# A change to a kernel

A Trainium2 kernel in raw Bass. Each change is traced through the code before it is run; then its result is given, and at the end why.

## The inputs

From the reference program:

~~~python
kernel_name = 'mk_perceiver_d1_seqx_r2_e82a37'
~~~

The reference program's inputs, by name, type and shape:

~~~text
x: float32 [2, 128, 512]
ctx_1024: float32 [2, 2048, 512]
L0_xattn_Wq: float32 [512, 512]
L0_xattn_bq: float32 [512]
L0_xattn_Wkv: float32 [512, 1024]
L0_xattn_bkv: float32 [1024]
L0_xattn_Wo: float32 [512, 512]
L0_xattn_bo: float32 [512]
L0_attn_Wq: float32 [512, 512]
L0_attn_Wk: float32 [512, 512]
L0_attn_Wv: float32 [512, 512]
L0_attn_Wo: float32 [512, 512]
L0_attn_bo: float32 [512]
L0_ffn_weight: float32 [512, 512]
L0_ffn_bias: float32 [512]
~~~

## The kernel

This version passes the check below. Parts that the changes do not touch are left out, as marked.

~~~python
import numpy as np
import concourse.bass as bass
from concourse import mybir
from contextlib import ExitStack
F32 = mybir.dt.float32
F32R = mybir.dt.float32r
I32 = mybir.dt.int32
ALU = mybir.AluOpType
ACT = mybir.ActivationFunctionType
AX = mybir.AxisListType
P = 128
B, TQ, E = 2, 128, 512
TK = 2048
H, D = 16, 32
C = E // P
HG = P // D
UK = 512
UT = UK // P
PAIRS = TK // UK
UNITS = B * PAIRS
SLOTS = UT * C
QSCALE = float(D) ** -0.5
LN_EPS = 1e-5
LH = 4
GG = C - 1
HALF = 64
GW = GG * P
NEG = -3.0e38
QB = 32
FP6_MAX = 7.5
ROUND = 1.5 * 2.0 ** 20
PIECES = {0: ("K", 0), 1: None, 2: ("V", 0), 3: None,
          4: ("T", 0), 5: ("K", 1), 6: ("V", 1), 7: None, 8: ("T", 1), 9: ("K", 2),
          10: ("V", 2), 11: ("T", 2), 12: ("K", 3), 13: ("V", 3), 14: ("T", 3), 15: None}
PER_UNIT = 12
HI_PER_UNIT = 12
PRO_PIECES = 16
PRO_HI = 16
def pieces_of(pieces, first_slot, last_slot, done):
    number, split = done
    out = {}
    for s in range(first_slot, last_slot):
        if pieces.get(s):
            kind, index = pieces[s]
            out[s] = (kind, index, number, split)
            number += 1
            split += {"T": 1, "K": 2, "V": 0}[kind]
    return out
HEAD = pieces_of(PIECES, 0, C, (0, 0))
REST = pieces_of(PIECES, C, SLOTS, (2, 2))
T_END = REST[14][2] + 1
LAST_REST = pieces_of({s: p for s, p in PIECES.items() if p and p[0] != "T" and p not in (("V", 2), ("V", 3))},
                      C, SLOTS, (2, 2))
LAST_PIECES = 2 + len(LAST_REST)
LAST_UNIT = pieces_of({0: ("V", 2), 2: ("V", 3)}, 0, SLOTS, (LAST_PIECES - PER_UNIT, 0))
ALL_PIECES = PRO_PIECES + PER_UNIT * (UNITS - 2) + LAST_PIECES + len(LAST_UNIT)
QUANT_SLOTS = [(0, s) for s in (4, 5, 7, 8, 9, 11, 12, 14)] + [(1, s) for s in (2, 3, 4, 5, 7)]
LAST_QUANT_SLOTS = [(UNITS - 2, s) for s in (4, 5, 7, 8, 8, 9, 11, 11, 12, 12, 14, 15, 15)]
QUANT_STEPS = len(QUANT_SLOTS)
FIRST_QUANT = 5
FFN_STEPS = FIRST_QUANT + QUANT_STEPS
FFN_LEAD = 8
WEIGHT_T_SLOTS = {4: 0, 8: 1, 9: 2, 11: 3}
WEIGHT_T_OUT_SLOTS = {5: 0, 9: 1, 10: 2, 12: 3}
OUT_SLOT, ADD_SLOT, NORM_SLOT, NORM_T_OUT_SLOT = 4, 7, 9, 11
CROSS_SLOTS, NORM_T_SLOT, LOCAL_SLOT, GLOBAL_SLOT = (5, 6), 10, 13, 15
def at(u, per_unit, base):
    return base if u is None else u * (2 * per_unit) + base
def q_part(q, rows, j):
    cols = slice((j % 2) * TQ, (j % 2 + 1) * TQ)
    return q[rows, :, :, j // 2, cols].rearrange("p b m q -> p (b m) q")
def q_pair(q, rows, pair):
    return q[rows, :, :, pair].rearrange("p b m n -> p (b m) n")
def flat3(a):
    return a.rearrange("p a b -> p (a b)")
def flat5(t):
    return t[:].rearrange("p a b c d -> p (a b c d)").bitcast(F32)
TAIL_SIGNALS = (
    "out_rows",
    "cross_proj",
# ... lines 81 to 103 left out
    "dots",
    "dots_masked",
    "dots_exp",
    "dots_soft",
# ... lines 108 to 122 left out
def perceiver_block(nc, x, ctx_in, xWq, xbq, xWkv, xbkv, xWo, xbo, aWq, aWk, aWv, aWo, abo, fW, fb, out):
    cx = ExitStack()
    with cx:
        def sb(name, shape, dt=F32):
            return cx.enter_context(nc.sbuf_tensor(name, shape, dt))
        def pb(name):
            return cx.enter_context(nc.psum_tensor(name, [P, 512], F32))
        def sem(name):
            return cx.enter_context(nc.semaphore(name))
        raw = sb("raw", [P, UT, E])
        ctxT_hi = sb("ctxT_hi", [P, 2, C, UK], F32R)
        ctxT_lo = sb("ctxT_lo", [P, 2, C, UK], F32R)
        kT = sb("kT", [P, 2, C, 2, UK], F32R)
        v = sb("v", [P, 2, UT, E])
        vn = sb("vn", [P, 2, E])
        ex = sb("ex", [P, 2, H, TQ])
# ... lines 139 to 144 left out
        bias_rows = sb("bias_rows", [P, 4, E])
        ident = sb("ident", [P, P])
        causal = sb("causal", [P, P])
        blocks = sb("blocks", [P, P])
# ... lines 149 to 159 left out
        with ExitStack() as until_projected:
            wkv_hi, wkv_lo = (
                until_projected.enter_context(nc.sbuf_tensor(name, [P, C, 2 * E], F32R)) for name in ("wkv_hi", "wkv_lo"))
        over_wkv = sb("over_wkv", [P, 4, C, E])
        def flat(t):
            return t.rearrange("p a b c -> p (a b c)") if len(t.shape) == 4 else t.rearrange("p a b -> p (a b)")
        wkv_raw = flat(ex[:]).rearrange("p (c n) -> p c n", c=C)
        wq = v[:, 1]
        xnT = flat(vn[:]).rearrange("p (c b q) -> p c b q", c=C, b=B)
        qs = outT
        wo = raw
        aWq_sb, aWk_sb, aWv_sb, aWo_sb = (over_wkv[:, n] for n in range(4))
        wdT = v[:, 0]
        normT = outT
        fw_f, v_f, vn_f = flat(fw[:]), flat(v[:, 1]), flat(vn[:])
        ex_f = ex[:].rearrange("p t h q -> p (t h q)")
        gq, gq_e, gk_e, gk = (v_f[:, n * GW:(n + 1) * GW] for n in range(4))
        gqT = v_f[:, 4 * GW:5 * GW].rearrange("p (m n) -> p m n", m=GG)
        dots_sb = ex_f[:, 0:1024].rearrange("p (b j k) -> p b j k", j=LH, b=B)
        dotsT = ex_f[:, 1024:2048].rearrange("p (b j k) -> p b j k", j=LH, b=B)
        attnT = ex_f[:, 2048:3072].rearrange("p (m b q) -> p m b q", m=C, b=B)
        kvm = ex_f[:, 3072:3072 + B * GW].rearrange("p (b m n) -> p b m n", b=B, m=GG)
        gv = vn_f[:, 0:GG * (P + 1)].rearrange("p (m n) -> p m n", m=GG)
        lq, lk, lv = (xn[:, :, n * P:(n + 1) * P] for n in range(3))
        score = [pb(f"score{m}") for m in range(C)]
        proj = [pb(f"proj{n}") for n in range(2)]
        att = [pb(f"att{b}") for b in range(B)]
        first_T = [proj[0], proj[1], score[2], score[3]]
        cross_bank = [att[0], score[0]]
        normT_bank = [att[0], score[0]]
        local_bank = [att[0], score[0]]
        gq_bank, gk_bank, gv_bank = proj[0], proj[1], att[0]
        dots_bank = [score[1], score[2], score[3], att[1]]
        gqT_bank = score[0]
        dotsT_bank = [score[1], score[2]]
        kv_bank = [score[3], att[1]]
        glob_bank, loc_bank = att[0], proj[1]
        self_bank = [score[0], proj[0]]
        quantT_bank = [score[1], score[2]]
        ffn_bank = [score[3], att[1]]
        x_loaded, wq_loaded, ctx_loaded, cols_loaded, wo_loaded = (
            sem(n) for n in ("x_loaded", "wq_loaded", "ctx_loaded", "cols_loaded", "wo_loaded"))
        wkv_loaded = [sem(f"wkv_loaded{n}") for n in range(2)]
        rows_loaded = sem("rows_loaded")
        fw_loaded = sem("fw_loaded")
        aw_loaded = {n: sem(f"aw{n}_loaded") for n in "qkvo"}
        consts = sem("consts")
        q_zero = sem("q_zero")
# ... lines 208 to 221 left out
        hi = sem("hi")
        drained = sem("drained")
        scored = sem("scored")
        maxed = sem("maxed")
# ... lines 226 to 228 left out
        mixed = sem("mixed")
# ... lines 230 to 232 left out
        done = {n: sem(n) for n in TAIL_SIGNALS}
        ctx_rows = ctx_in.rearrange("b (i p t) e -> i b p t e", p=P, t=UT)
        def weight(w):
            return w.rearrange("(c p) n -> p c n", p=P)
        block = cx.enter_context(nc.Block())
        @block.sync
        def _(sp):
# ... lines 240 to 256 left out
            sp.wait_ge(piece, PRO_PIECES + PER_UNIT * (UNITS - 3) + T_END)
            sp.dma_start(wo[:], weight(xWo)).then_inc(wo_loaded, 16)
            sp.wait_ge(piece, ALL_PIECES)
            for n, w, place in zip("qkvo", (aWq, aWk, aWv, aWo), (aWq_sb, aWk_sb, aWv_sb, aWo_sb)):
# ... lines 261 to 266 left out
        def _(pool):
            nc.gpsimd.memset(ident[:], 0.0).then_inc(consts, 1)
            nc.gpsimd.memset(minus_half[:], -0.5).then_inc(consts, 1)
            nc.gpsimd.memset(causal[:], 0.0).then_inc(consts, 1)
            nc.gpsimd.memset(blocks[:], 1.0).then_inc(consts, 1)
            pool.wait_ge(consts, 4)
            nc.gpsimd.affine_select(out=ident[:], in_=ident[:], compare_op=ALU.not_equal, fill=1.0, base=0,
                                    pattern=[[-1, P]], channel_multiplier=1).then_inc(consts, 1)
            nc.gpsimd.memset(flat5(q_hi), 0.0).then_inc(q_zero, 1)
# ... lines 276 to 285 left out
            def add_bias(n, b):
                nc.gpsimd.tensor_tensor(xt[:, b], xt[:, b], bias_rows[:, n], ALU.add).then_inc(done["bias_added"], 1)
            def power(b):
                nc.gpsimd.tensor_tensor(rstd[:, b:b + 1], var_eps[:, b:b + 1], minus_half[:, b:b + 1], ALU.pow
                                        ).then_inc(done["rstd_tail"], 1)
            def scale(b, t, count):
                pool.wait_ge(summed, count)
                nc.gpsimd.tensor_tensor(
                    vn[:, t % 2].rearrange("p (h d) -> p h d", h=H), v[:, b, t].rearrange("p (h d) -> p h d", h=H),
                    rsums[:, t % 2].unsqueeze(2).to_broadcast([P, H, D]), ALU.mult).then_inc(scaled, 1)
# ... lines 296 to 299 left out
            with pool.Fori(0, PAIRS - 1) as i:
                for b in range(B):
                    for t in range(UT):
                        scale(b, t, i * (2 * UT) + (UT * b + t + 1))
            for t in range(UT):
                scale(0, t, UT * (UNITS - 2) + t + 1)
            scale(1, 0, UT * (UNITS - 1) + 1)
            pool.wait_ge(done["var_ready"], 1)
            power(0)
            for t in (1, 2):
                scale(1, t, UT * (UNITS - 1) + t + 1)
            pool.wait_ge(done["norm_ready"], 1)
            add_bias(2, 0)
            pool.wait_ge(mixed, B + UT * UNITS)
            nc.gpsimd.memset(gv[:, :, P:P + 1], 1.0).then_inc(done["attn_zero"], 1)
            nc.gpsimd.memset(attnT[:, 1:, :, 0:HALF], 0.0).then_inc(done["attn_zero"], 1)
# ... lines 316 to 326 left out
        def _(act):
            act.dma_start(wkv_raw[:, :, 0:E], weight(xWkv)[:, :, 0:E]).then_inc(wkv_loaded[0], 16)
            act.dma_start(bq_col[:], xbq.rearrange("(m p) -> p m", p=P), allow_slow_non_contiguous=True
                          ).then_inc(cols_loaded, 16)
            act.dma_start(bk_col[:], xbkv[0:E].rearrange("(m p) -> p m", p=P), allow_slow_non_contiguous=True
                          ).then_inc(cols_loaded, 16)
            act.dma_start(wkv_raw[:, :, E:], weight(xWkv)[:, :, E:]).then_inc(wkv_loaded[1], 16)
            def split_weight(n):
                act.wait_ge(wkv_loaded[n // C], 16)
                cols = slice(n * P, (n + 1) * P)
                nc.scalar.activation(wkv_hi[:, :, cols], wkv_raw[:, :, cols], ACT.Copy).then_inc(w_hi, 1)
            def split_T(c, par, bank, count):
                act.wait_ge(piece, count)
                nc.scalar.activation(ctxT_hi[:, par, c], bank[:], ACT.Copy).then_inc(hi, 1)
            def split_K(m, par, bank, count):
                act.wait_ge(piece, count)
                for pair in range(2):
                    rows = slice(pair * 2 * D, (pair + 1) * 2 * D)
                    nc.scalar.activation(kT[rows, par, m, pair], bank[rows], ACT.Identity,
                                         bias=bk_col[rows, m:m + 1]).then_inc(hi, 1)
            for c in range(C):
                split_T(c, 0, first_T[c], c + 1)
            for n in range(C):
                split_weight(n)
            act.wait_ge(cols_loaded, 32)
            split_K(0, 0, proj[0], C + 1)
            for b in range(B):
                act.wait_ge(xT_done, b + 1)
                nc.scalar.activation(xnT[:, :, b], score[b][:].rearrange("p (c q) -> p c q", c=C),
                                     ACT.Copy).then_inc(xT_out, 1)
            for m in range(1, C):
                split_K(m, 0, proj[m % 2], C + m + 1)
            for n in range(C, 2 * C):
                split_weight(n)
            act.wait_ge(bq_ready, 1)
            for m in range(C):
                act.wait_ge(q_done, 2 * (m // 2) + 2)
                nc.scalar.activation(qs[:, :, m], score[2 + m // 2][:, (m % 2) * 256:(m % 2) * 256 + 256]
                                     .rearrange("p (b q) -> p b q", b=B), ACT.Identity,
                                     bias=bq_col[:, m:m + 1], scale=QSCALE).then_inc(q_out, 1)
            for c in range(C):
                split_T(c, 1, proj[c % 2], 2 * C + c + 1)
            act.wait_ge(q_out, C)
            act.wait_ge(q_zero, 2)
            for j in range(HG):
                rows = slice(D * j, D * j + D)
                nc.scalar.activation(q_part(q_hi, rows, j), qs[rows].rearrange("p b m q -> p (b m) q"), ACT.Copy
                                     ).then_inc(q_split, 1)
            act.wait_ge(q_split, HG)
            nc.scalar.activation(q_pair(q_hi, slice(2 * D, P), 0), q_pair(q_hi, slice(0, 2 * D), 0).bitcast(F32),
                                 ACT.Copy).then_inc(q_copied, 1)
            def attention(u, uc, b, slots, pieces):
                for s in slots:
                    t, m = divmod(s, C)
                    act.wait_ge(maxed, at(u, SLOTS, SLOTS * uc + s + 1))
                    if m == 0 and not (u is None and uc == 0 and t == 0):
                        act.wait_ge(mixed, at(u, UT, B + UT * uc + t - 1))
                    for j in range(HG):
                        h = HG * m + j
                        ins = nc.scalar.activation(ex[:, t % 2, h], score[m][:, j * TQ:(j + 1) * TQ], ACT.Exp,
                                                   bias=negmax[:, m, j:j + 1], accum_out=sums[:, t % 2, h:h + 1])
                    ins.then_inc(exped, 1)
                    if s in pieces and pieces[s][0] != "V":
                        kind, c, number, _ = pieces[s]
                        split = split_K if kind == "K" else split_T
                        split(c, 1 - b if kind == "K" else b, proj[number % 2],
                              at(u, PER_UNIT, PRO_PIECES + PER_UNIT * uc + number + 1))
                    if u is None and uc == UNITS - 1:
                        if s in WEIGHT_T_OUT_SLOTS:
                            r = WEIGHT_T_OUT_SLOTS[s]
                            act.wait_ge(done["w_T"], r + 1)
                            if r == 0:
                                act.wait_ge(scaled, UT * (UNITS - 1))
                            nc.scalar.activation(wdT[:, :, r * P:(r + 1) * P],
                                                 proj[r % 2][:].rearrange("p (c o) -> p c o", c=C),
                                                 ACT.Copy).then_inc(done["w_T_out"], 1)
            def local_out(b):
                act.wait_ge(done["local_done"], b + 1)
                nc.scalar.activation(lq[:, b], local_bank[b][:, 0:P], ACT.Copy, scale=QSCALE
                                     ).then_inc(done["local_out"], 1)
                nc.scalar.activation(xn[:, b, P:3 * P], local_bank[b][:, P:3 * P], ACT.Copy
                                     ).then_inc(done["local_out"], 1)
# ... lines 409 to 416 left out
            def local_exp(b):
                act.wait_ge(done["dots_masked"], b + 1)
                for j in range(LH):
                    g = LH * b + j
                    ins = nc.scalar.activation(dots_sb[:, b, j], dots_sb[:, b, j], ACT.Exp,
                                               bias=small[:, 4, g:g + 1], accum_out=small[:, 5, g:g + 1])
                ins.then_inc(done["dots_exp"], 1)
            def dots_T_out(b):
                act.wait_ge(done["dots_T"], b + 1)
                nc.scalar.activation(dotsT[:, b].rearrange("p j k -> p (j k)"), dotsT_bank[b][:], ACT.Copy
                                     ).then_inc(done["dots_T_out"], 1)
# ... lines 428 to 447 left out
            for b in range(B):
                act.wait_ge(done["quant_T"], b + 1)
                nc.scalar.activation(flat3(normT[:, b]), quantT_bank[b][:], ACT.Copy).then_inc(done["quant_T_out"], 1)
        @block.tensor
        def _(pe):
            def transposed(c, par, bank, raw_wait):
                if c == 0:
                    pe.wait_ge(ctx_loaded, raw_wait)
                for t in range(UT):
                    ins = nc.tensor.transpose(bank[:, t * P:(t + 1) * P], raw[:, t, c * P:(c + 1) * P], ident[:])
                ins.then_inc(piece, 1)
            def keys(m, par, bank, last_chunk=None):
                for c in range(C):
                    if last_chunk is not None and c == C - 1:
                        pe.wait_ge(drained, last_chunk)
                    w = slice(m * P, (m + 1) * P)
                    nc.tensor.matmul(proj[bank][:], wkv_hi[:, c, w], ctxT_hi[:, par, c], start=c == 0, stop=False)
                    nc.tensor.matmul(proj[bank][:], wkv_hi[:, c, w], ctxT_lo[:, par, c], start=False, stop=False)
                    ins = nc.tensor.matmul(proj[bank][:], wkv_lo[:, c, w], ctxT_hi[:, par, c],
                                           start=False, stop=c == C - 1)
                ins.then_inc(piece, 1)
            def values(t, par, bank):
                for c in range(C):
                    k = slice(t * P, (t + 1) * P)
                    nc.tensor.matmul(proj[bank][:], ctxT_hi[:, par, c, k], wkv_hi[:, c, E:], start=c == 0, stop=False)
                    nc.tensor.matmul(proj[bank][:], ctxT_hi[:, par, c, k], wkv_lo[:, c, E:], start=False, stop=False)
                    ins = nc.tensor.matmul(proj[bank][:], ctxT_lo[:, par, c, k], wkv_hi[:, c, E:],
                                           start=False, stop=c == C - 1)
                ins.then_inc(piece, 1)
            pe.wait_ge(consts, 5)
            for c in range(C):
                transposed(c, 0, first_T[c], 16)
            pe.wait_ge(drained, C)
            def first_keys(m):
                pe.wait_ge(w_ready, m + 1)
                pe.wait_ge(drained, C + m - 1)
                keys(m, 0, m % 2)
            first_keys(0)
            for b in range(B):
                pe.wait_ge(xn_ready, b + 1)
                for c in range(C):
                    ins = nc.tensor.transpose(score[b][:, c * P:(c + 1) * P], xn[:, b, c * P:(c + 1) * P], ident[:])
                ins.then_inc(xT_done, 1)
            for m in range(1, C):
                first_keys(m)
            pe.wait_ge(xT_out, B)
            pe.wait_ge(wq_loaded, 16)
            for m in range(C):
                for c in range(C):
                    ins = nc.tensor.matmul(score[2 + m // 2][:, (m % 2) * 256:(m % 2) * 256 + 256],
                                           wq[:, c, m * P:(m + 1) * P], xnT[:, c].rearrange("p b q -> p (b q)"),
                                           start=c == 0, stop=c == C - 1)
                ins.then_inc(q_done, 1)
            for n in range(2 * C, 3 * C):
                pe.wait_ge(drained, n - 1)
                transposed(n - 2 * C, 1, proj[n % 2], 32)
            pe.wait_ge(w_ready, 2 * C)
            for n in range(3 * C, 4 * C):
                pe.wait_ge(drained, n - 1)
                values(n - 3 * C, 0, n % 2)
            pe.wait_ge(q_ready, HG + 1)
            pe.wait_ge(q_copied, 1)
            pe.wait_ge(mixed, B)
            def mix(b, t, count):
                pe.wait_ge(scaled, count)
                for m in range(C):
                    for j in range(HG):
                        h = HG * m + j
                        ins = nc.tensor.matmul(att[b][D * j:D * j + D, m * TQ:(m + 1) * TQ],
                                               vn[:, t % 2, h * D:(h + 1) * D], ex[:, t % 2, h],
                                               start=False, stop=True, skip_group_check=True)
                ins.then_inc(mixed, 1)
            def attention(u, uc, b, slots, pieces):
                ahead = b if uc == UNITS - 1 else 1 - b
                for s in slots:
                    t, m = divmod(s, C)
                    if s >= C or not (u is None and uc == 0):
                        pe.wait_ge(exped, at(u, SLOTS, SLOTS * uc + s - C + 1))
                    k = slice(t * P, (t + 1) * P)
                    for pair in range(2):
                        heads = score[m][:, pair * 2 * TQ:(pair + 1) * 2 * TQ]
                        nc.tensor.matmul(heads, kT[:, b, m, pair, k], q_hi[:, b, m, pair], start=True, stop=False)
                        ins = nc.tensor.matmul(heads, kT[:, b, m, pair, k], q_lo[:, b, m, pair],
                                               start=False, stop=True)
                    ins.then_inc(scored, 1)
                    if s in pieces:
                        kind, c, number, _ = pieces[s]
                        pe.wait_ge(drained, at(u, PER_UNIT, PRO_PIECES + PER_UNIT * uc + number - 1))
                        if kind == "K":
                            keys(c, 1 - b, number % 2,
                                 None if c else at(u, PER_UNIT, PRO_PIECES + PER_UNIT * uc))
                        elif kind == "V":
                            values(c, ahead, number % 2)
                        else:
                            transposed(c, b, proj[number % 2], at(u, 16, 16 * (uc + 3)))
                    if m == C - 1 and not (u is None and uc == 0 and t == 0):
                        before = (t - 1) % UT
                        mix(b if t else 1 - b, before, at(u, UT, UT * uc + t))
                    if u is None and uc == UNITS - 1:
                        beside_last_unit(s)
            def beside_last_unit(s):
                if s in WEIGHT_T_SLOTS:
                    r = WEIGHT_T_SLOTS[s]
                    pe.wait_ge(done["w_quant"], C)
                    pe.wait_ge(drained, ALL_PIECES)
                    if r >= 2:
                        pe.wait_ge(done["w_T_out"], r - 1)
                    for c in range(C):
                        ins = nc.tensor.transpose(proj[r % 2][:, c * P:(c + 1) * P],
                                                  fw[:, r, c * P:(c + 1) * P], ident[:])
                    ins.then_inc(done["w_T"], 1)
                if s in CROSS_SLOTS:
# ... lines 560 to 570 left out
            def cross(b, groups):
                pe.wait_ge(wo_loaded, 16)
                pe.wait_ge(done["out_rows"], b + 1)
                for m in groups:
                    ins = nc.tensor.matmul(cross_bank[b][:], outT[:, b, m], wo[:, m], start=m == 0, stop=m == C - 1)
                if m == C - 1:
                    ins.then_inc(done["cross_proj"], 1)
            def transpose_rows(b):
                pe.wait_ge(done["norm_ready"], b + 1)
                for c in range(C):
                    ins = nc.tensor.transpose(normT_bank[b][:, c * P:(c + 1) * P], xn[:, b, c * P:(c + 1) * P], ident[:])
                ins.then_inc(done["norm_T"], 1)
            def local(b):
                pe.wait_ge(done["norm_T_out"], b + 1)
                for n, w in enumerate((aWq_sb, aWk_sb, aWv_sb)):
                    for c in range(C):
                        tokens, dims = normT[:, b, c], w[:, c, 0:P]
                        lhsT, rhs = (tokens, dims) if n == 2 else (dims, tokens)
                        ins = nc.tensor.matmul(local_bank[b][:, n * P:(n + 1) * P], lhsT, rhs,
                                               start=c == 0, stop=c == C - 1)
                ins.then_inc(done["local_done"], 1)
            def global_part(b, bank, half, w, signal):
                for c in range(C):
                    ins = nc.tensor.matmul(bank[b * HALF:(b + 1) * HALF, 0:GW],
                                           normT[:, b, c, half * HALF:(half + 1) * HALF], w[:, c, P:],
                                           start=c == 0, stop=c == C - 1)
                ins.then_inc(done[signal], 1)
            attention(None, 0, 0, range(0, C), HEAD)
            with pe.Fori(0, PAIRS - 1) as i:
                attention(i, 0, 0, range(C, SLOTS), REST)
                attention(i, 1, 1, range(0, C), HEAD)
                attention(i, 1, 1, range(C, SLOTS), REST)
                attention(i, 2, 0, range(0, C), HEAD)
            attention(None, UNITS - 2, 0, range(C, SLOTS), LAST_REST)
            attention(None, UNITS - 1, 1, range(0, SLOTS), LAST_UNIT)
            mix(1, UT - 1, UT * UNITS)
            def dots(b):
                pe.wait_ge(done["local_out"], 2 * b + 2)
                for j in range(LH):
                    ins = nc.tensor.matmul(dots_bank[j][:, b * TQ:(b + 1) * TQ], lq[D * j:D * j + D, b],
                                           lk[D * j:D * j + D, b], start=True, stop=True)
                ins.then_inc(done["dots"], 1)
            def transpose_dots(b):
                pe.wait_ge(done["dots_soft"], b + 1)
                pe.wait_ge(done["dots_masked"], B)
                for j in range(LH):
                    ins = nc.tensor.transpose(dotsT_bank[b][:, j * P:(j + 1) * P], dots_sb[:, b, j], ident[:])
                ins.then_inc(done["dots_T"], 1)
            def keep_clock(n):
                pe.wait_ge(done["dots_masked"], B)
                for _ in range(n):
                    nc.tensor.matmul(dots_bank[1][:], ident[:], wo[:, 0], start=True, stop=True)
            cross(1, range(C))
            dots(0)
            pe.wait_ge(done["w_T_out"], C)
            global_part(0, gk_bank, 0, aWk_sb, "gk_done")
            transpose_rows(1)
            local(1)
            global_part(1, gq_bank, 1, aWq_sb, "gq_done")
            dots(1)
            global_part(1, gk_bank, 0, aWk_sb, "gk_done")
            for b in range(B):
                global_part(b, gv_bank, 0, aWv_sb, "gv_done")
            pe.wait_ge(done["gq_soft"], 1)
            for m in range(GG):
                ins = nc.tensor.transpose(gqT_bank[:, m * P:(m + 1) * P], gq_e[:, m * P:(m + 1) * P], ident[:])
            ins.then_inc(done["gq_T"], 1)
            transpose_dots(0)
            pe.wait_ge(done["gk_ready"], 1)
            pe.wait_ge(done["gv_out"], 1)
            for b in range(B):
                rows = slice(HALF * b, HALF * (b + 1))
                for m in range(GG):
                    ins = nc.tensor.matmul(kv_bank[b][:, m * (P + 1):(m + 1) * (P + 1)],
                                           gk[rows, m * P:(m + 1) * P], gv[rows, m], start=True, stop=True)
                ins.then_inc(done["kv_done"], 1)
            transpose_dots(1)
            pe.wait_ge(done["gq_T_out"], 1)
            for b in range(B):
                pe.wait_ge(done["kv_ready"], b + 1)
                for m in range(GG):
                    n = B * m + b
                    ins = nc.tensor.matmul(glob_bank[:, n * HALF:(n + 1) * HALF], kvm[:, b, m],
                                           gqT[:, m, b * HALF:(b + 1) * HALF], start=True, stop=True)
            ins.then_inc(done["glob_done"], 1)
            pe.wait_ge(done["dots_T_out"], B)
            for b in range(B):
                for j in range(LH):
                    ins = nc.tensor.matmul(loc_bank[D * j:D * j + D, b * TQ:(b + 1) * TQ], lv[:, b, D * j:D * j + D],
                                           dotsT[:, b, j], start=True, stop=True)
            ins.then_inc(done["loc_done"], 1)
            pe.wait_ge(done["glob_out"], 1)
            pe.wait_ge(done["attn_zero"], 2)
            pe.wait_ge(aw_loaded["o"], 16)
            for b in range(B):
                for m in (1, 2, 3, 0):
                    if m == 0:
                        pe.wait_ge(done["loc_out"], 1)
                    ins = nc.tensor.matmul(self_bank[b][:], attnT[:, m, b], aWo_sb[:, m], start=m == 1, stop=m == 0)
                ins.then_inc(done["self_proj"], 1)
            for b in range(B):
                if b:
                    keep_clock(3)
                pe.wait_ge(done["quantised"], b + 1)
                for c in range(C):
                    ins = nc.tensor.transpose(quantT_bank[b][:, c * P:(c + 1) * P], xn[:, b, c * P:(c + 1) * P], ident[:])
                ins.then_inc(done["quant_T"], 1)
                pe.wait_ge(done["quant_T_out"], b + 1)
                for c in range(C):
                    ins = nc.tensor.matmul(ffn_bank[b][:], normT[:, b, c], wdT[:, c], start=c == 0, stop=c == C - 1)
                ins.then_inc(done["ffn_done"], 1)
        @block.vector
        def _(dve):
            steps = [0]
            def link(ins):
                steps[0] += 1
                ins.then_inc(dve_step, 1)
                dve.wait_ge(dve_step, steps[0])
            def variance(b):
                link(nc.vector.bn_stats(stats[:, b], xt[:, b]))
                link(nc.vector.bn_aggr(mv[:, b], stats[:, b]))
                return nc.vector.tensor_scalar(var_eps[:, b:b + 1], mv[:, b, 1:2], LN_EPS, None, ALU.add)
            def normalise(b):
                return nc.vector.tensor_scalar(xn[:, b], xt[:, b], mv[:, b, 0:1], rstd[:, b:b + 1],
                                               ALU.subtract, ALU.mult)
            def residual(b, bank, bias_count):
                dve.wait_ge(done["bias_added"], bias_count)
                link(nc.vector.tensor_tensor(xt[:, b], bank[:], xt[:, b], ALU.add))
                variance(b).then_inc(done["var_ready"], 1)
            def quantise(step, src, y, p2, t, amax, rscale, scale):
                nb = src.shape[1] // QB
                V = nc.vector
                def by_block(a):
                    return a.rearrange("p (n k) -> p n k", k=QB)
                def wide(s):
                    return s.unsqueeze(2).to_broadcast([P, nb, QB])
                return {
                    0: lambda: V.tensor_reduce(amax, by_block(src), AX.X, ALU.max, apply_absolute_value=True),
                    1: lambda: V.tensor_scalar(scale, amax, 1.0 / FP6_MAX, 1e-30, ALU.mult, ALU.max),
                    2: lambda: V.reciprocal(rscale, scale),
# ... lines 711 to 722 left out
            for b in range(B):
                nc.vector.memset(att[b][:], 0.0).then_inc(mixed, 1)
            def low_weight(n):
                cols = slice(n * P, (n + 1) * P)
                dve.wait_ge(w_hi, n + 1)
                nc.vector.tensor_tensor(wkv_lo[:, :, cols], wkv_raw[:, :, cols], wkv_hi[:, :, cols].bitcast(F32),
                                        ALU.subtract).then_inc(w_ready, 1)
            def drain_T(c, par, bank, hi_count):
                dve.wait_ge(hi, hi_count)
                nc.vector.tensor_tensor(ctxT_lo[:, par, c], bank[:], ctxT_hi[:, par, c].bitcast(F32),
                                        ALU.subtract).then_inc(drained, 1)
            def drain_K(m, par, bank, hi_count):
                for pair in range(2):
                    dve.wait_ge(hi, hi_count + pair)
                    rows = slice(pair * 2 * D, (pair + 1) * 2 * D)
                    others = slice((1 - pair) * 2 * D, (2 - pair) * 2 * D)
                    ins = nc.vector.scalar_tensor_tensor(
                        kT[others, par, m, pair], bank[rows], bk_col[rows, m:m + 1],
                        kT[rows, par, m, pair].bitcast(F32), ALU.add, ALU.subtract)
                ins.then_inc(drained, 1)
            def drain_V(t, par, bank, count):
                dve.wait_ge(piece, count)
                nc.vector.tensor_tensor(v[:, par, t], bank[:], bias_rows[:, 0], ALU.add).then_inc(drained, 1)
            for c in range(C):
                drain_T(c, 0, first_T[c], c + 1)
            low_weight(0)
            dve.wait_ge(x_loaded, 16)
            for b in range(B):
                variance(b).then_inc(var_first, 1)
            dve.wait_ge(rstd_first, 1)
            for b in range(B):
                normalise(b).then_inc(xn_ready, 1)
            for n in range(1, C):
                low_weight(n)
            dve.wait_ge(cols_loaded, 32)
            nc.vector.tensor_scalar(bq_col[:], bq_col[:], QSCALE, None, ALU.mult).then_inc(bq_ready, 1)
            for m in range(C):
                drain_K(m, 0, proj[m % 2], C + 2 * m + 1)
            for n in range(C, 2 * C):
                low_weight(n)
            for c in range(C):
                drain_T(c, 1, proj[c % 2], 3 * C + c + 1)
            dve.wait_ge(rows_loaded, 16 * 4)
            dve.wait_ge(q_done, C)
            for j in range(HG):
                rows = slice(D * j, D * j + D)
                dve.wait_ge(q_split, j + 1)
                nc.vector.tensor_tensor(q_part(q_lo, rows, j), qs[rows].rearrange("p b m q -> p (b m) q"),
                                        q_part(q_hi, rows, j).bitcast(F32), ALU.subtract).then_inc(q_ready, 1)
                if j:
                    drain_V(j - 1, 0, proj[(j - 1) % 2], 3 * C + j)
            nc.vector.tensor_copy(q_pair(q_hi, slice(0, 2 * D), 1), q_pair(q_hi, slice(2 * D, P), 1).bitcast(F32)
                                  ).then_inc(q_ready, 1)
            drain_V(UT - 1, 0, proj[(UT - 1) % 2], 4 * C)
            def attention(u, uc, b, slots, pieces):
                ahead = b if uc == UNITS - 1 else 1 - b
                for s in slots:
                    t, m = divmod(s, C)
                    dve.wait_ge(scored, at(u, SLOTS, SLOTS * uc + s + 1))
                    nc.vector.tensor_reduce(negmax[:, m], score[m][:].rearrange("p (j q) -> p j q", j=HG), AX.X,
                                            ALU.max, negate=True).then_inc(maxed, 1)
                    if m == 1 and not (u is None and uc == 0 and t == 0):
                        dve.wait_ge(exped, at(u, SLOTS, SLOTS * uc + s - 1))
                        nc.vector.reciprocal(rsums[:, (t - 1) % 2], sums[:, (t - 1) % 2]).then_inc(summed, 1)
                    if s - 1 in slots and s - 1 in pieces:
                        kind, c, number, split = pieces[s - 1]
                        if kind == "V":
                            drain_V(c, ahead, proj[number % 2], at(u, PER_UNIT, PRO_PIECES + PER_UNIT * uc + number + 1))
                        else:
                            drain = drain_K if kind == "K" else drain_T
                            drain(c, 1 - b if kind == "K" else b, proj[number % 2],
                                  at(u, HI_PER_UNIT, PRO_HI + HI_PER_UNIT * uc + split + 1))
                    quant_slots = LAST_QUANT_SLOTS if u is None else QUANT_SLOTS
                    for step in range(QUANT_STEPS):
                        if quant_slots[step] == (uc, s):
# ... lines 798 to 800 left out
            def quantise_weight(u, step):
                links = QUANT_STEPS - 1
                if step == 0:
                    dve.wait_ge(fw_loaded, 16)
                else:
                    dve.wait_ge(quant_step, links * (C - 1) + step if u is None else u * links + step)
                row = fw[:, C - 1] if u is None else fw[:, bass.ds(u, 1)].rearrange("p o e -> p (o e)")
                quantise(step, row, xn[:, 0], xn[:, 1], flat3(outT[:, 1]), *(small[:, n, 0:16] for n in range(3))
                         ).then_inc(quant_step if step < links else done["w_quant"], 1)
            def rows_out(b):
                dve.wait_ge(mixed, B + UT * (UNITS - 1 + b))
                nc.vector.tensor_copy(flat3(outT[:, b]), att[b][:]).then_inc(done["out_rows"], 1)
            def norm_T_out(b):
                dve.wait_ge(done["norm_T"], b + 1)
                nc.vector.tensor_copy(flat3(normT[:, b]), normT_bank[b][:]).then_inc(done["norm_T_out"], 1)
            def beside_last_unit(s):
                if s == OUT_SLOT:
                    rows_out(0)
                if s == ADD_SLOT:
                    dve.wait_ge(done["cross_proj"], 1)
                    residual(0, cross_bank[0], B)
                if s == NORM_SLOT:
                    dve.wait_ge(done["rstd_tail"], 1)
                    normalise(0).then_inc(done["norm_ready"], 1)
                if s == NORM_T_OUT_SLOT:
                    norm_T_out(0)
# ... lines 827 to 835 left out
            link(nc.vector.reciprocal(rsums[:, 1], sums[:, 1]))
            dve.wait_ge(scaled, UT * UNITS - 1)
            dve.wait_ge(mixed, B + UT * UNITS - 2)
            nc.vector.tensor_tensor(
                vn[:, 1].rearrange("p (h d) -> p h d", h=H), v[:, 1, UT - 1].rearrange("p (h d) -> p h d", h=H),
                rsums[:, 1].unsqueeze(2).to_broadcast([P, H, D]), ALU.mult).then_inc(scaled, 1)
            def mask_dots(b):
                dve.wait_ge(done["dots"], b + 1)
                for j in range(LH):
                    ins = nc.vector.tensor_tensor(dots_sb[:, b, j], dots_bank[j][:, b * TQ:(b + 1) * TQ], causal[:],
                                                  ALU.add)
                link(ins)
                if b == 0:
                    norm_T_out(1)
                nc.vector.tensor_reduce(small[:, 4, LH * b:LH * b + LH], dots_sb[:, b], AX.X, ALU.max, negate=True
                                        ).then_inc(done["dots_masked"], 1)
            def soften_dots(b):
                dve.wait_ge(done["dots_exp"], b + 1)
                g = slice(LH * b, LH * b + LH)
                link(nc.vector.reciprocal(small[:, 7, g], small[:, 5, g]))
                nc.vector.tensor_tensor(dots_sb[:, b], dots_sb[:, b], small[:, 7, g].unsqueeze(2).to_broadcast([P, LH, TQ]),
                                        ALU.mult).then_inc(done["dots_soft"], 1)
# ... lines 858 to 866 left out
            def by_head(a):
                return a.rearrange("p (h d) -> p h d", d=D)
            def over_dims(a):
                return a.unsqueeze(2).to_broadcast([P, GW // D, D])
# ... lines 871 to 898 left out
            def ffn_step(b, n):
                V = nc.vector
                cols = slice(b * E, (b + 1) * E)
                if n == 0:
                    dve.wait_ge(done["self_proj"], b + 1)
                    dve.wait_ge(done["bias_added"], B + B)
                    ins = V.tensor_tensor(xt[:, b], self_bank[b][:], xt[:, b], ALU.add)
                else:
                    dve.wait_ge(rows_step[b], n)
                    if n == 1:
# ... lines 909 to 913 left out
                    elif n == 4:
                        dve.wait_ge(done["rstd_tail"], B + b + 1)
                        ins = normalise(b)
                    else:
                        ins = quantise(n - FIRST_QUANT, xn[:, b], fw_f[:, cols], fw_f[:, B * E:][:, cols], vn_f[:, cols],
                                       *(small[:, k, 16 * b:16 * b + 16] for k in range(3)))
                ins.then_inc(rows_step[b] if n < FFN_STEPS - 1 else done["quantised"], 1)
            for n in range(FFN_STEPS + FFN_LEAD):
                if n < FFN_STEPS:
# ... lines 923 to 929 left out
_INS = ["x", "ctx_1024", "L0_xattn_Wq", "L0_xattn_bq", "L0_xattn_Wkv", "L0_xattn_bkv", "L0_xattn_Wo", "L0_xattn_bo",
        "L0_attn_Wq", "L0_attn_Wk", "L0_attn_Wv", "L0_attn_Wo", "L0_attn_bo", "L0_ffn_weight", "L0_ffn_bias"]
def kernel(**inputs):
# ... lines 933 to 938 left out
    for name in _INS:
        a = _np.ascontiguousarray(inputs[name])
        arrays[f"in_{name}"] = a
        args.append(nc.dram_tensor(f"in_{name}", a.shape, _mybir.dt.from_np(a.dtype), kind="ExternalInput").ap())
    args.append(nc.dram_tensor("result", (2, 128, 512), _mybir.dt.float32, kind="ExternalOutput").ap())
# ... lines 944 to 946 left out
~~~

## The check

Each version is built for the chip and then run in the instruction-level simulator with its race detector on. The run must end, and the outputs must be finite and agree with the reference within bounds. A version can fail by a data race, a semaphore race, a deadlock, NaN or inf, wrong values, a read of memory that it has not written, or a refusal by the build. The simulator fills memory that was never written with NaN and refuses most reads of bytes that still belong to an earlier tile.

## Change 1, to the kernel above

~~~diff
--- before.py
+++ after.py
@@ -57,6 +57,7 @@
 QUANT_SLOTS = [(0, s) for s in (4, 5, 7, 8, 9, 11, 12, 14)] + [(1, s) for s in (2, 3, 4, 5, 7)]
 LAST_QUANT_SLOTS = [(UNITS - 2, s) for s in (4, 5, 7, 8, 8, 9, 11, 11, 12, 12, 14, 15, 15)]
 QUANT_STEPS = len(QUANT_SLOTS)
+WARM_UP = 10
 FIRST_QUANT = 5
 FFN_STEPS = FIRST_QUANT + QUANT_STEPS
 FFN_LEAD = 8
@@ -184,6 +185,7 @@
         score = [pb(f"score{m}") for m in range(C)]
         proj = [pb(f"proj{n}") for n in range(2)]
         att = [pb(f"att{b}") for b in range(B)]
+        second_T = [proj[0], proj[1], score[0], score[1]]
         first_T = [proj[0], proj[1], score[2], score[3]]
         cross_bank = [att[0], score[0]]
         normT_bank = [att[0], score[0]]
@@ -346,7 +348,9 @@
                                          bias=bk_col[rows, m:m + 1]).then_inc(hi, 1)
             for c in range(C):
                 split_T(c, 0, first_T[c], c + 1)
-            for n in range(C):
+                if c == 1:
+                    split_weight(0)
+            for n in range(1, C):
                 split_weight(n)
             act.wait_ge(cols_loaded, 32)
             split_K(0, 0, proj[0], C + 1)
@@ -365,7 +369,7 @@
                                      .rearrange("p (b q) -> p b q", b=B), ACT.Identity,
                                      bias=bq_col[:, m:m + 1], scale=QSCALE).then_inc(q_out, 1)
             for c in range(C):
-                split_T(c, 1, proj[c % 2], 2 * C + c + 1)
+                split_T(c, 1, second_T[c], 2 * C + c + 1)
             act.wait_ge(q_out, C)
             act.wait_ge(q_zero, 2)
             for j in range(HG):
@@ -474,14 +478,20 @@
                     ins = nc.tensor.matmul(proj[bank][:], ctxT_lo[:, par, c, k], wkv_hi[:, c, E:],
                                            start=False, stop=c == C - 1)
                 ins.then_inc(piece, 1)
+            def keep_clock(n, bank, rhs):
+                for _ in range(n):
+                    nc.tensor.matmul(bank[:, 0:rhs.shape[1]], ident[:], rhs, start=True, stop=True)
             pe.wait_ge(consts, 5)
+            keep_clock(WARM_UP, score[1], ident[:])
             for c in range(C):
                 transposed(c, 0, first_T[c], 16)
-            pe.wait_ge(drained, C)
             def first_keys(m):
                 pe.wait_ge(w_ready, m + 1)
-                pe.wait_ge(drained, C + m - 1)
-                keys(m, 0, m % 2)
+                if m == 0:
+                    pe.wait_ge(drained, C - 1)
+                else:
+                    pe.wait_ge(drained, C + m - 1)
+                keys(m, 0, m % 2, None if m else C)
             first_keys(0)
             for b in range(B):
                 pe.wait_ge(xn_ready, b + 1)
@@ -498,13 +508,14 @@
                                            wq[:, c, m * P:(m + 1) * P], xnT[:, c].rearrange("p b q -> p (b q)"),
                                            start=c == 0, stop=c == C - 1)
                 ins.then_inc(q_done, 1)
-            for n in range(2 * C, 3 * C):
-                pe.wait_ge(drained, n - 1)
-                transposed(n - 2 * C, 1, proj[n % 2], 32)
+            for c in range(C):
+                if c < 2:
+                    pe.wait_ge(drained, 2 * C + c - 1)
+                transposed(c, 1, second_T[c], 32)
             pe.wait_ge(w_ready, 2 * C)
-            for n in range(3 * C, 4 * C):
-                pe.wait_ge(drained, n - 1)
-                values(n - 3 * C, 0, n % 2)
+            for t in range(UT):
+                pe.wait_ge(drained, 2 * C + t + 1 if t < 2 else 3 * C + t - 1)
+                values(t, 0, t % 2)
             pe.wait_ge(q_ready, HG + 1)
             pe.wait_ge(q_copied, 1)
             pe.wait_ge(mixed, B)
@@ -616,10 +627,6 @@
                 for j in range(LH):
                     ins = nc.tensor.transpose(dotsT_bank[b][:, j * P:(j + 1) * P], dots_sb[:, b, j], ident[:])
                 ins.then_inc(done["dots_T"], 1)
-            def keep_clock(n):
-                pe.wait_ge(done["dots_masked"], B)
-                for _ in range(n):
-                    nc.tensor.matmul(dots_bank[1][:], ident[:], wo[:, 0], start=True, stop=True)
             cross(1, range(C))
             dots(0)
             pe.wait_ge(done["w_T_out"], C)
@@ -644,7 +651,9 @@
                     ins = nc.tensor.matmul(kv_bank[b][:, m * (P + 1):(m + 1) * (P + 1)],
                                            gk[rows, m * P:(m + 1) * P], gv[rows, m], start=True, stop=True)
                 ins.then_inc(done["kv_done"], 1)
+            keep_clock(1, att[0], wo[:, 0])
             transpose_dots(1)
+            keep_clock(1, att[0], wo[:, 0])
             pe.wait_ge(done["gq_T_out"], 1)
             for b in range(B):
                 pe.wait_ge(done["kv_ready"], b + 1)
@@ -669,8 +678,7 @@
                     ins = nc.tensor.matmul(self_bank[b][:], attnT[:, m, b], aWo_sb[:, m], start=m == 1, stop=m == 0)
                 ins.then_inc(done["self_proj"], 1)
             for b in range(B):
-                if b:
-                    keep_clock(3)
+                keep_clock((8, 0)[b], att[0], wo[:, 0])
                 pe.wait_ge(done["quantised"], b + 1)
                 for c in range(C):
                     ins = nc.tensor.transpose(quantT_bank[b][:, c * P:(c + 1) * P], xn[:, b, c * P:(c + 1) * P], ident[:])
@@ -745,7 +753,8 @@
                 nc.vector.tensor_tensor(v[:, par, t], bank[:], bias_rows[:, 0], ALU.add).then_inc(drained, 1)
             for c in range(C):
                 drain_T(c, 0, first_T[c], c + 1)
-            low_weight(0)
+                if c == 1:
+                    low_weight(0)
             dve.wait_ge(x_loaded, 16)
             for b in range(B):
                 variance(b).then_inc(var_first, 1)
@@ -761,7 +770,7 @@
             for n in range(C, 2 * C):
                 low_weight(n)
             for c in range(C):
-                drain_T(c, 1, proj[c % 2], 3 * C + c + 1)
+                drain_T(c, 1, second_T[c], 3 * C + c + 1)
             dve.wait_ge(rows_loaded, 16 * 4)
             dve.wait_ge(q_done, C)
             for j in range(HG):
~~~

### Trace

1. The diff in order.
 - Constant `WARM_UP = 10`.
 - List `second_T = [proj[0], proj[1], score[0], score[1]]`.
 - ACT: `split_weight(0)` moves between `split_T` 1 and 2; the remaining loop starts at 1.
 - ACT: the second-unit `split_T` reads `second_T[c]`.
 - PE: `keep_clock(n, bank, rhs)` is redefined earlier without a wait; ten warm-up matmuls go into `score[1]`.
 - PE: `pe.wait_ge(drained, C)` is removed; `first_keys(0)` waits for C-1, then for C at its last chunk.
 - PE: second transposes go to `second_T`, with waits only for c<2; the `values` waits are renumbered.
 - PE tail: the old `keep_clock` with its `dots_masked` wait goes; new calls write `att[0]` around `transpose_dots(1)` and eight times before the first quantised transpose.
 - DVE: `low_weight(0)` moves after `drain_T` 1; the second `drain_T` reads `second_T[c]`.

2. Names and shapes. `keep_clock` is defined in the PE function before its first call, and the old inner definition is gone. `bank[:, 0:rhs.shape[1]]` is 128 columns for `ident[:]` and 512 for `wo[:, 0]`, since `wo = raw` is [P, UT, E]. Each fits one 2 KiB bank. The operands are fp32 in SBUF and the output is fp32 in PSUM, legal for TensorE. `(8, 0)[b]` gives 0 for b=1, so no matmul there.

3. Warm-up. Is `ident` written? `pe.wait_ge(consts, 5)` stands directly before the call and is the same wait that guards the transposes which read `ident`. The next write to `score[1]` is the xT transpose for b=1, also on PE; the Trainium skill states that matmuls start and complete in program order. ACT reads `score[1]` only after `xT_done` reaches 2. Closed.

4. Could the reordered ACT and DVE streams deadlock? ACT runs T0, T1, weight 0, T2, T3. `split_weight(0)` waits for `wkv_loaded[0]`, a DMA issued at the start of ACT's own queue. DVE runs T0, T1, `low_weight(0)` (waits `w_hi` 1), T2, T3. The four transposes on PE wait for consts and `ctx_loaded` alone. No cycle. The counts hold: `split_weight` increments `w_hi`, not `hi`, so `drain_T` c still needs `hi` c+1; `low_weight` increments `w_ready`, so `drained` still ends at 4.

5. `first_keys(0)`: `w_ready` 1, `drained` 3. Its first matmul overwrites `proj[0]`; the readers are `split_T` 0 and `drain_T` 0, both finished at `drained` 1, because the drain waits for `hi` 1. Chunks 0, 1, 2 read `ctxT_hi` and `ctxT_lo`, complete at `drained` 3. Chunk 3 meets `pe.wait_ge(drained, last_chunk)` with last_chunk = C = 4, so chunk 3 of both is written. `w_ready` 1 means `wkv_lo` for columns 0:128 exists, and `low_weight(0)` itself waited for `w_hi` 1. DVE's T3 needs nothing that `keys(0)` supplies, so the mid-loop wait can be met.

6. What else leaned on the removed wait at C? The q matmuls write `score[2]` and `score[3]`, formerly `first_T` 2 and 3. PE has already passed `drained` 4 inside `keys(0)`. `first_keys(1)` waits for 4, which covers `proj[1]`; m=2 waits for 5, which is `drain_K(0)`; m=3 waits for 6. All banks are free.

7. Second transposes, `piece` 9 to 12. c=0 waits for `drained` 2C-1 = 7: `proj[0]` was last used by keys 2, whose drain is the seventh. c=1 waits for 8: keys 3 in `proj[1]`. Are `score[0]` and `score[1]` free for c=2, 3 without a wait? Their last readers are the `xnT` copies on ACT, and `pe.wait_ge(xT_out, B)` precedes the q matmuls. `ctx_loaded` 32 is waited for at c=0. ACT's `split_T` c waits for `piece` 9+c; DVE's drain waits for `hi` 13+c, and `hi` before it is 4 + 2*4 = 12. Both read the same `second_T[c]` that PE wrote, and the drain follows the split, so the two engines do not meet in one bank.

8. Are values' targets free? t=0 waits for `drained` 9 (drain of second T 0 out of `proj[0]`), t=1 for 10 (`proj[1]`), t=2 for 13 (`drain_V` 0, after 8 + 4), t=3 for 14. On the DVE side `drain_V(j-1)` waits for `piece` 12+j, so 13 is values 0. DVE reaches `drain_V(0)` at j=1 after `q_split` 2; ACT reaches that after its second splits and `q_zero`, none of which needs values. No cycle.

9. Slot 0 of the first attention overwrites `score[0]` with no `exped` wait. Are `split_T` 2 and `drain_T` 2 of the second unit done with it? `values(2)` waited for `drained` 13, which passes 11 and 12, the drains of `score[0]` and `score[1]`; those drains waited for the ACT splits. `score[2]` and `score[3]`, read for `qs`, are covered by `q_ready` 5 through `q_split`, which follows ACT's `q_out` wait. Closed. `PRO_PIECES` 16 and `PRO_HI` 16 are still met: 4+4+4+4 and 4+8+4.

10. Tail, first two clock matmuls into `att[0]`. It was `gv_bank`. PE passed `pe.wait_ge(done["gv_out"], 1)` before the kv matmuls, and those read `gv` of both batches, so that count must cover the whole evacuation; the lines of that copy are left out. Earlier readers of `att[0]` (rows_out, residual, norm_T_out, local_out of batch 0) precede `dots(0)`'s `local_out` 2. Does stale data remain for `glob_bank = att[0]`? Each global matmul has `start=True`; six pieces of 64 columns overwrite columns 0:384, and `glob_done` marks the last. Columns beyond are unused as attnT has GG = 3 chunks. PE order keeps the clock matmuls ahead.

11. The eight later ones. PE waited for `glob_out` 1 before self-projection, whose `attnT[:, 1:]` operands come from `glob_bank`. The printed later PE writes and bank assignments give `att[0]` no further use: `self_bank` is `score[0]`, `proj[0]`; `quantT_bank` is `score[1]`, `score[2]`; `ffn_bank` is `score[3]`, `att[1]`. `wo` was awaited by `cross` through `wo_loaded`, and the earlier code still read it later, at b=1.

12. The lost `dots_masked` wait: it guarded writes into `dots_bank[1]`, no longer made. `transpose_dots` still waits for `dots_masked` B before overwriting `score[1]`, and the quantised transposes follow `dots_T_out` B. Nothing else hung on it.

13. Partly left out: attention, beside_last_unit, ffn_step, kernel, quantise; also the `sync` loads, which count `piece`, whose order and totals stay the same. No fault was found. The riskiest new access is the second-unit T2 transpose into `score[0]` and its reuse by slot 0; `pe.wait_ge(xT_out, B)` closes the front and the `values` wait for `drained` 3C+1 closes the back. The forecast is that the check passes.

Verdict before the run: it passes the check (chance of passing: 91 in 100).

### Result

The version passed the check.

## Why change 1 passed

A near version failed with a data race:

~~~text
PsumBankConflict: PSUM bank conflict (core 0): PE WRITE(att0) and the earlier DVE WRITE(att0) both use PSUM bank 6, partitions 0-31, and nothing orders them: the earlier instruction is DVE instruction #1 and engine PE is only synchronized with DVE instructions through #0.
Prior Instruction I-2311 : DVE Memset out=[dt.float32@att0_set:[[512, 128], [1, 512]]] mode=Const constant=0  update:S[mixed]++1
Current Instruction I-832 :  PE Matmult wait:S[consts]>=5 out=[dt.float32@att0_set:[[512, 128], [1, 128]]] in=[dt.float32@ident_set:[[128, 128], [1, 128]], dt.float32@ident_set:[[128, 128], [1, 128]]] start_tensor_calc=True stop_tensor_calc=True tile_size=(128, 128) tile_position=(0, 0) 
~~~

From that version to this one:

~~~diff
--- before.py
+++ after.py
@@ -479,9 +479,9 @@
                                            start=False, stop=c == C - 1)
                 ins.then_inc(piece, 1)
-            def keep_clock(n, rhs):
+            def keep_clock(n, bank, rhs):
                 for _ in range(n):
-                    nc.tensor.matmul(att[0][:, 0:rhs.shape[1]], ident[:], rhs, start=True, stop=True)
+                    nc.tensor.matmul(bank[:, 0:rhs.shape[1]], ident[:], rhs, start=True, stop=True)
             pe.wait_ge(consts, 5)
-            keep_clock(WARM_UP, ident[:])
+            keep_clock(WARM_UP, score[1], ident[:])
             for c in range(C):
                 transposed(c, 0, first_T[c], 16)
@@ -652,7 +652,7 @@
                                            gk[rows, m * P:(m + 1) * P], gv[rows, m], start=True, stop=True)
                 ins.then_inc(done["kv_done"], 1)
-            keep_clock(1, wo[:, 0])
+            keep_clock(1, att[0], wo[:, 0])
             transpose_dots(1)
-            keep_clock(1, wo[:, 0])
+            keep_clock(1, att[0], wo[:, 0])
             pe.wait_ge(done["gq_T_out"], 1)
             for b in range(B):
@@ -679,5 +679,5 @@
                 ins.then_inc(done["self_proj"], 1)
             for b in range(B):
-                keep_clock((8, 0)[b], wo[:, 0])
+                keep_clock((8, 0)[b], att[0], wo[:, 0])
                 pe.wait_ge(done["quantised"], b + 1)
                 for c in range(C):
~~~

The place that could most easily break is the warm-up, because it is the first PE work and waits only for `consts` to reach 5, which Pool alone raises. At that moment DVE may still be running `nc.vector.memset(att[b][:], 0.0).then_inc(mixed, 1)`, and PE has passed no wait on DVE; its first wait on `mixed` itself, `pe.wait_ge(mixed, B)`, comes after the values.

The line that keeps it right is `keep_clock(WARM_UP, score[1], ident[:])`. In the printed lines, no other engine touches `score[1]` before the xT transpose. PE itself makes that next write, and ACT copies `score[1]` out only after `xT_done` reaches 2.

The near version's `keep_clock` was fixed to `att[0]`. Its message pairs PE instruction I-832, waiting on `S[consts]>=5`, with DVE Memset I-2311 on `att0`, bank 6, with nothing ordering them.

The deciding rule is in the message and in the Trainium skill's PSUM page: a TensorE write and a VectorE write on one bank and quadrant must be ordered, whatever the addresses.

The other moved accesses hold too: `pe.wait_ge(xT_out, B)` frees `score[0]` and `score[1]` for the second transposes, and the `values` wait for `drained` 13 covers their drains, counts 11 and 12, before attention reuses them. The simulator pass says nothing about the chip.

The trace in hindsight. Step 3 decided the warm-up: it checked `ident` and the next users of `score[1]`. It did not mention the DVE memsets of `att`, the hazard the near version met; steps 7 to 9 close the bank reuse with correct counts.

Step 10 is false where it says "attnT has GG = 3 chunks". `attnT` is built with `m=C`, so it has 4; the three chunks `attnT[:, 1:]` are the ones its step 11 links to `glob_bank`. The figure of 384 columns is right.

Step 10 rested on left-out lines for what `gv_out` 1 covers, and step 11 for `glob_out` 1. The pass settles in the simulator that the later `att[0]` matmuls meet no unordered reader.

To carry over. When dummy matmuls are added at the start of a PE stream, check every other engine's initial writes to the chosen PSUM bank, such as a DVE memset, and whether a PE wait for them comes before the matmuls.
